# A change to a kernel

A Trainium2 kernel in Tile. Each change is traced through the code before it is run; then its result is given, and at the end why.

## The inputs

From the reference program:

~~~python
kernel_name = 'mk_seq_preln_d1_jaxref_r8_f338ad'
_drawn_inputs = setup_inputs
def setup_inputs(seed: int=0):
    np.random.seed(seed)
    _w = jnp.asarray
    def _L0_attn_setup():
        import jax, jax.numpy as jnp
        import numpy as np
        B, S, E, H, D = (4, 256, 128, 16, 64)
        def _large_negative_number(dtype):
            return jnp.asarray(-0.7 * jnp.finfo(dtype).max, dtype=dtype)
        key = jax.random.key(seed)
        k1, k2, k3 = jax.random.split(key, 3)
        x = jax.random.normal(k1, (B, S, E), dtype=jnp.float32)
        qkv_w = jax.random.normal(k2, (E, H, 3 * D), dtype=jnp.float32) * (1.0 / np.sqrt(E))
        qkv_b = jnp.zeros((H, 3 * D), dtype=jnp.float32)
        out_w = jax.random.normal(k3, (H, D, E), dtype=jnp.float32) * (1.0 / np.sqrt(H * D))
        out_b = jnp.zeros((E,), dtype=jnp.float32)
        return {'x': x, 'qkv_w': qkv_w, 'qkv_b': qkv_b, 'out_w': out_w, 'out_b': out_b}
    _L0_attn_in = _L0_attn_setup()
    def _L0_ffn_setup():
        import jax, jax.numpy as jnp
        import numpy as np
        TOP_K = 2
        def _ffn(x, gw, uw, dw):
            return jax.nn.silu(x @ gw.T) * (x @ uw.T) @ dw.T
        key = jax.random.key(seed)
        ks = jax.random.split(key, 8)
        w = lambda k, shape: jax.random.normal(k, shape, jnp.float32) * 0.02
        return dict(x=jax.random.normal(ks[0], (4, 256, 128), jnp.float32), gate_w=w(ks[1], (8, 128)), expert_gate=w(ks[2], (8, 352, 128)), expert_up=w(ks[3], (8, 352, 128)), expert_down=w(ks[4], (8, 128, 352)), shared_gate=w(ks[5], (352, 128)), shared_up=w(ks[6], (352, 128)), shared_down=w(ks[7], (128, 352)))
    _L0_ffn_in = _L0_ffn_setup()
    _d = {'L0_attn_x': _L0_attn_in['x'], 'L0_attn_qkv_w': _L0_attn_in['qkv_w'], 'L0_attn_qkv_b': _L0_attn_in['qkv_b'], 'L0_attn_out_w': _L0_attn_in['out_w'], 'L0_attn_out_b': _L0_attn_in['out_b'], 'L0_ffn_gate_w': _L0_ffn_in['gate_w'], 'L0_ffn_expert_gate': _L0_ffn_in['expert_gate'], 'L0_ffn_expert_up': _L0_ffn_in['expert_up'], 'L0_ffn_expert_down': _L0_ffn_in['expert_down'], 'L0_ffn_shared_gate': _L0_ffn_in['shared_gate'], 'L0_ffn_shared_up': _L0_ffn_in['shared_up'], 'L0_ffn_shared_down': _L0_ffn_in['shared_down']}
    _x0 = _d['L0_attn_x']
    _d['L0_attn_x'] = jax.random.normal(jax.random.fold_in(jax.random.key(seed), 1), (1, 2048, 128), dtype=_x0.dtype)
    del _x0
    return _d
def setup_inputs(seed=0):
    import zlib
    import numpy as np
    out = dict(_drawn_inputs(seed))
    spreads = {'L0_attn_qkv_b': (0.0, 0.1), 'L0_attn_out_b': (0.0, 0.1)}
    factors = {'L0_ffn_gate_w': 8.0,
     'L0_ffn_expert_gate': 8.0,
     'L0_ffn_expert_up': 8.0,
     'L0_ffn_expert_down': 8.0,
     'L0_ffn_shared_gate': 5.962,
     'L0_ffn_shared_up': 5.923,
     'L0_ffn_shared_down': 5.963}
    for name, (base, spread) in spreads.items():
        noise = np.random.default_rng([zlib.crc32(name.encode()), seed]).standard_normal(out[name].shape)
        drawn = base * np.exp(spread * noise) if base else spread * noise
        out[name] = jnp.asarray(drawn.astype(out[name].dtype))
    for name, factor in factors.items():
        out[name] = (out[name] * factor).astype(out[name].dtype)
    return out
~~~

## The kernel

This version passes the check below.

~~~python
from contextlib import ExitStack
import concourse.bass as bass
import concourse.tile as tile
from concourse import mybir
from concourse._compat import with_exitstack
from concourse.bass import ts
from concourse.masks import make_identity
F32 = mybir.dt.float32
F32R = mybir.dt.float32r
BF16 = mybir.dt.bfloat16
AF = mybir.ActivationFunctionType
ALU = mybir.AluOpType
AX = mybir.AxisListType
P = 128
W = 512
F32_MAX = 3.4028234663852886e38
MASKED = -0.7 * F32_MAX
LN_EPS = 1e-5
@with_exitstack
def attention_then_moe(
    ctx: ExitStack,
    tc: tile.TileContext,
    x: bass.AP,
    qkv_w: bass.AP,
    qk_b: bass.AP,
    v_b: bass.AP,
    out_w: bass.AP,
    out_b: bass.AP,
    gate_w: bass.AP,
    w_gate: bass.AP,
    w_up: bass.AP,
    w_down: bass.AP,
    out: bass.AP,
):
    nc = tc.nc
    _, S, E = x.shape
    _, _, H, D = qkv_w.shape
    F, NX, _ = w_down.shape
    NE = NX - 1
    NT = S // P
    NP = H // 2
    NG = S // W
    NB = W // P
    SCALE = 1.0 / D**0.5
    FCH = [(f0, min(P, F - f0)) for f0 in range(0, F, P)]
    NFC = len(FCH)
    x2 = x.rearrange("b (t p) e -> p (b t) e", p=P)
    out2 = out.rearrange("b (t p) e -> p (b t) e", p=P)
    const = ctx.enter_context(tc.tile_pool(name="const", bufs=1))
    small = ctx.enter_context(tc.tile_pool(name="small", bufs=3))
    xr = const.tile([P, NT, E], F32, name="xr")
    for g in range(NG):
        nc.sync.dma_start(xr[:, ts(g, NB), :], x2[:, ts(g, NB), :])
    bqk = const.tile([P, 2, NP], F32, name="bqk")
    wo = const.tile([P, NP, E], F32, name="wo")
    gwT = const.tile([E, NE], F32, name="gwT")
    bvT = const.tile([P, NP], F32, name="bvT")
    ob = const.tile([P, E], F32, name="ob")
    nc.scalar.preload_act_table_set("natural_log_exp_and_others")
    ident = const.tile([P, P], F32, name="ident")
    make_identity(nc, ident)
    ones = const.tile([P, D], F32, name="ones")
    nc.vector.memset(ones, 1.0)
    mask = const.tile([P, W], F32, name="mask")
    nc.gpsimd.memset(mask, 0.0)
    nc.gpsimd.affine_select(
        out=mask[:, W - P :],
        in_=mask[:, W - P :],
        compare_op=ALU.is_ge,
        fill=MASKED,
        base=0,
        pattern=[[-1, P]],
        channel_multiplier=1,
    )
    enum = const.tile([P, NB, NE], F32, name="enum")
    for e in range(NE):
        nc.gpsimd.memset(enum[:, :, e : e + 1], float(e - NE))
    comb = const.tile([P, NT, NE], F32, name="comb")
    psum = ctx.enter_context(tc.tile_pool(name="psum", bufs=2, space=bass.MemoryType.PSUM))
    def bank(name):
        return psum.tile([P, W], F32, tag="m", name=name)
    def layernorm(g, tag, norm):
        stats = small.tile([P, NB, 6], F32, tag="stats", name=f"stats_{tag}{g}")
        mv = small.tile([P, NB, 2], F32, tag="mv", name=f"mv_{tag}{g}")
        for t in range(NB):
            nc.vector.bn_stats(stats[:, t, :], xr[:, NB * g + t, :])
        for t in range(NB):
            nc.vector.bn_aggr(mv[:, t, :], stats[:, t, :])
        ve = small.tile([P, NB], F32, tag="ve", name=f"ve_{tag}{g}")
        nc.vector.tensor_scalar_add(ve, mv[:, :, 1], LN_EPS)
        rstd = small.tile([P, NB], F32, tag="rstd", name=f"rstd_{tag}{g}")
        nc.scalar.activation(rstd, ve, AF.Ln)
        nc.scalar.activation(rstd, rstd, AF.Exp, scale=-0.5)
        fix = small.tile([P, NB], F32, tag="fix", name=f"fix_{tag}{g}")
        nc.vector.tensor_mul(fix, rstd, rstd)
        nc.vector.tensor_mul(fix, fix, ve)
        nc.vector.tensor_scalar(fix, fix, -0.5, 1.5, ALU.mult, ALU.add)
        nc.vector.tensor_mul(rstd, rstd, fix)
        xn = norm.tile([P, NB, E], F32, tag="aT", name=f"xn_{tag}{g}", bufs=3)
        for t in range(NB):
            nc.vector.tensor_scalar(
                xn[:, t, :],
                xr[:, NB * g + t, :],
                mv[:, t, 0:1],
                rstd[:, t : t + 1],
                ALU.subtract,
                ALU.mult,
            )
        return xn
    def transposed(g, xn, tag):
        pt = bank(f"pt_{tag}{g}")
        for t in range(NB):
            nc.tensor.transpose(pt[:, ts(t, P)], xn[:, t, :], ident)
        return pt
    def route(g, zT):
        def t8(tag):
            return small.tile([P, NB, NE], F32, tag=tag, name=f"{tag}_{g}")
        def t1(tag):
            return small.tile([P, NB], F32, tag=tag, name=f"{tag}_{g}")
        def wide(t):
            return t.unsqueeze(2).to_broadcast([P, NB, NE])
        pr = bank(f"pr_{g}")
        for t in range(NB):
            nc.tensor.matmul(
                pr[:, ts(t, NE)], zT[:, ts(NB * g + t, P)], gwT, start=True, stop=True
            )
        lg = t8("lg")
        nc.vector.tensor_copy(lg.rearrange("p t e -> p (t e)"), pr[:, : NB * NE])
        def first_best(logits, k):
            best = t1(f"best{k}")
            nc.vector.tensor_reduce(best, logits, AX.X, ALU.max)
            eq = t8(f"eq{k}")
            nc.vector.tensor_tensor(eq, logits, wide(best), ALU.is_equal)
            nc.vector.tensor_mul(eq, eq, enum)
            low = t1(f"low{k}")
            nc.vector.tensor_reduce(low, eq, AX.X, ALU.min)
            hot = t8(f"hot{k}")
            nc.vector.tensor_tensor(hot, enum, wide(low), ALU.is_equal)
            return best, hot
        best, hot1 = first_best(lg, 1)
        rest = t8("rest")
        nc.vector.scalar_tensor_tensor(rest, hot1, -0.9 * F32_MAX, lg, ALU.mult, ALU.add)
        _, hot2 = first_best(rest, 2)
        nc.vector.tensor_add(hot1, hot1, hot2)
        pe = t8("pe")
        nc.vector.tensor_sub(pe, lg, wide(best))
        nc.scalar.activation(pe, pe, AF.Exp)
        tot = t1("tot")
        nc.vector.tensor_reduce(tot, pe, AX.X, ALU.add)
        nc.vector.reciprocal(tot, tot)
        nc.vector.tensor_mul(pe, pe, wide(tot))
        nc.vector.tensor_mul(pe, pe, hot1)
        top = t1("top")
        nc.vector.tensor_reduce(top, pe, AX.X, ALU.add)
        nc.vector.tensor_scalar_add(top, top, 1e-20)
        nc.vector.reciprocal(top, top)
        nc.vector.tensor_mul(comb[:, ts(g, NB), :], pe, wide(top))
    at = ExitStack()
    pool = at.enter_context(tc.tile_pool(name="attn", bufs=2))
    psp = at.enter_context(tc.tile_pool(name="psp", bufs=2, space=bass.MemoryType.PSUM))
    once = at.enter_context(tc.tile_pool(name="once", bufs=1))
    QD = 4
    raws, whls = {}, {}
    def load_w(q):
        raws[q] = pool.tile([E, 3, QD, D], F32, tag="wq", name=f"wq_{q}")
        nc.scalar.dma_start(raws[q], qkv_w[:, :, ts(q, QD), :])
    def split_w(q, engs):
        raw = raws.pop(q)
        t = pool.tile([E, 2, 3, QD, D], F32R, tag="whl", name=f"whl_{q}")
        engs[0](t[:, 0], raw)
        engs[1](t[:, 1], raw, t[:, 0].bitcast(F32))
        whls[q] = t
    load_w(0)
    nc.scalar.dma_start(bqk, qk_b)
    load_w(1)
    nc.sync.dma_start(wo, out_w.rearrange("(j two) d e -> (two d) j e", two=2))
    nc.sync.dma_start(bvT, v_b)
    nc.sync.dma_start(ob, out_b.partition_broadcast(P))
    nc.sync.dma_start(gwT, gate_w)
    xh = once.tile([E, S], F32R, name="xh")
    xl = once.tile([E, S], F32R, name="xl")
    Q = 32
    negs = []
    for r in range(2):
        neg = once.tile([P, NB, Q + 1], F32, name=f"neg{r}")
        nc.vector.memset(neg, 0.0)
        negs.append(neg)
    NK = 2 * NG - 1
    kts = []
    for r in range(NK):
        kt = once.tile([P, 4, W], F32R, name=f"kt{r}")
        for sl in (1, 3):
            nc.scalar.activation(
                kt[D : D + 1, sl, :], mask[D : D + 1, :], AF.Exp, scale=0.0
            )
        kts.append(kt)
    steps = [(j, g) for j in range(NP) for g in range(NG)]
    qts, vts = {}, {}
    made, maxed = set(), set()
    def kt_of(j, g):
        return kts[(j * NG + g) % NK]
    act = nc.scalar.activation
    up, dn = slice(0, D), slice(D, 2 * D)
    def qk_parts(s, which):
        j, g = steps[s]
        held = {}
        def low(dst, rows, hi):
            nc.vector.scalar_tensor_tensor(
                dst,
                held["pq"][rows],
                bqk[rows, which, j : j + 1],
                hi.bitcast(F32),
                ALU.add,
                ALU.subtract,
            )
        def high(dst, rows):
            act(dst, held["pq"][rows], AF.Identity, bias=bqk[rows, which, j : j + 1])
        def first():
            w = whls[2 * j // QD]
            hs = slice(2 * j % QD, 2 * j % QD + 2)
            cols = ts(g, W)
            pq = held["pq"] = bank(f"pq_{s}_{which}")
            nc.tensor.matmul(pq, w[:, 0, which, hs, :], xh[:, cols], start=True, stop=False)
            nc.tensor.matmul(pq, w[:, 0, which, hs, :], xl[:, cols], start=False, stop=False)
            nc.tensor.matmul(pq, w[:, 1, which, hs, :], xh[:, cols], start=False, stop=True)
            if which == 0:
                qts[s] = pool.tile([P, 4, W], F32R, tag="qt", name=f"qt_{s}", bufs=4)
            t = held["t"] = qts[s] if which == 0 else kt_of(j, g)
            high(t[up, 0, :], up)
            low(t[dn, 0, :] if which == 0 else t[up, 1, :], up, t[up, 0, :])
        def second():
            t = held["t"]
            high(t[dn, 2, :], dn)
            low(t[up, 2, :] if which == 0 else t[up, 3, :], dn, t[dn, 2, :])
        def third():
            t = held["t"]
            if which == 0:
                high(t[up, 1, :], up)
                high(t[up, 3, :], dn)
            else:
                high(t[dn, 0, :], up)
                high(t[up, 2, :], dn)
            made.add((s, which))
        return [(first, 571, 663), (second, 571, 663), (third, 1142, 0)]
    def v_parts(q, g):
        def half(i):
            if i == 0:
                vts[q, g] = pool.tile([P, NB, QD * D], F32, tag="vt", name=f"vt_{q}_{g}", bufs=6)
            vt, w = vts[q, g], whls[q]
            pv = bank(f"pv_{q}_{g}_{i}").rearrange("p (t c) -> p t c", t=2)
            for t in range(2):
                tok = ts(NB * g + 2 * i + t, P)
                nc.tensor.matmul(pv[:, t, :], xh[:, tok], w[:, 0, 2], start=True, stop=False)
                nc.tensor.matmul(pv[:, t, :], xh[:, tok], w[:, 1, 2], start=False, stop=False)
                nc.tensor.matmul(pv[:, t, :], xl[:, tok], w[:, 0, 2], start=False, stop=True)
            nc.scalar.copy(vt[:, 2 * i : 2 * i + 2, :], pv)
            made.add((q, g, i))
        return [(lambda i=i: half(i), 478, 0) for i in range(2)]
    mxs = {}
    def max_unit(s, b, c):
        j, g = steps[s]
        if (b, c) == (0, 0):
            mxs[s] = small.tile([P, 2, NB, NG], F32, tag="mx", name=f"mx_{s}")
        mx = mxs[s]
        last = c == g
        cw = (b + 1) * P if last else W
        for h in range(2):
            rows = slice(h * D, (h + 1) * D)
            sc = psp.tile([P, W], F32, tag="sm", name=f"sm_{s}_{b}_{c}_{h}")
            nc.tensor.matmul(
                sc[:, :cw],
                qts[s][rows, 2 * h, ts(b, P)],
                kt_of(j, c)[rows, 2 * h, :cw],
                start=True,
                stop=True,
            )
            m = mx[:, h, b, c : c + 1]
            if last:
                junk = pool.tile([P, W], BF16, tag="junk", name=f"junk_{s}_{b}_{h}")
                nc.vector.tensor_tensor_reduce(
                    out=junk[:, :cw],
                    in0=sc[:, :cw],
                    in1=mask[:, W - cw :],
                    scale=1.0,
                    scalar=-F32_MAX,
                    op0=ALU.add,
                    op1=ALU.max,
                    accum_out=m,
                )
            else:
                nc.vector.tensor_reduce(m, sc, AX.X, ALU.max)
    def max_parts(s):
        j, g = steps[s]
        def done():
            neg = negs[s % 2]
            nc.vector.tensor_reduce(
                neg[:, :, 0 : Q + 1 : Q],
                mxs.pop(s)[:, :, :, : g + 1].rearrange("p h b c -> p b h c"),
                AX.X,
                ALU.max,
                negate=True,
            )
        def turn():
            neg = negs[s % 2]
            pm = bank(f"pm_{s}")
            for b in range(NB):
                nc.tensor.transpose(pm[: Q + 1, ts(b, P)], neg[:, b, :], ident)
            for h in range(2):
                nc.scalar.copy(qts[s][D : D + 1, 2 * h + 1, :], pm[Q * h : Q * h + 1, :])
            maxed.add(s)
        return [(done, 0, 100), (turn, 956, 0)]
    accs, probs, avs = {}, {}, {}
    def order_of(g):
        return [NB * g + t for t in range(NB)] + list(range(NB * g))
    def scores(s, i):
        j, g = steps[s]
        kb = order_of(g)[i]
        q0 = max(0, kb - NB * g) * P
        kt, kc = kt_of(j, kb // NB), ts(kb % NB, P)
        qt = qts[s]
        p = pool.tile(
            [P, 2, W], F32, tag="acc" if i == 0 else "p", name=f"p_{s}_{i}", bufs=2 if i == 0 else 4
        )
        for h in range(2):
            st = psp.tile([P, W], F32, tag="st", name=f"st_{s}_{i}_{h}")
            nc.tensor.matmul(
                st[:, q0:], kt[:, 2 * h, kc], qt[:, 2 * h, q0:], start=True, stop=False
            )
            nc.tensor.matmul(
                st[:, q0:],
                kt[: D + 1, 2 * h + 1, kc],
                qt[: D + 1, 2 * h + 1, q0:],
                start=False,
                stop=True,
            )
            nc.scalar.activation(p[:, h, q0:], st[:, q0:], AF.Exp, scale=SCALE)
        if kb >= NB * g:
            d = p[:, :, q0 : q0 + P]
            nc.gpsimd.affine_select(
                out=d,
                in_=d,
                compare_op=ALU.is_ge,
                fill=0.0,
                base=0,
                pattern=[[0, 2], [1, P]],
                channel_multiplier=-1,
            )
        probs[s, i] = p
        if i == 0:
            accs[s] = p
    def times_v(s, i):
        j, g = steps[s]
        kb = order_of(g)[i]
        n = len(order_of(g))
        q0 = max(0, kb - NB * g) * P
        if i == 0:
            avs[s] = psp.tile([P, W], F32, tag="av", name=f"av_{s}")
        av, p = avs[s], probs.pop((s, i))
        vt = vts[2 * j // QD, kb // NB]
        for h in range(2):
            c0 = (2 * j % QD + h) * D
            nc.tensor.matmul(
                av[h * D : (h + 1) * D, q0:],
                vt[:, kb % NB, c0 : c0 + D],
                p[:, h, q0:],
                start=(i == 0),
                stop=(i == n - 1),
            )
        if i > 0:
            acc = accs[s]
            nc.gpsimd.tensor_add(acc[:, 0, q0:], acc[:, 0, q0:], p[:, 0, q0:])
            eng = nc.gpsimd if i % 2 and i < n - 2 else nc.vector
            eng.tensor_add(acc[:, 1, q0:], acc[:, 1, q0:], p[:, 1, q0:])
    def end_parts(s):
        j, g = steps[s]
        held = {}
        def total():
            acc = accs.pop(s)
            bc = held["bc"] = bank(f"bc_{s}")
            for h in range(2):
                nc.tensor.matmul(
                    bc[h * D : (h + 1) * D, :], ones, acc[:, h, :], start=True, stop=True
                )
            r = held["r"] = pool.tile([P, W], F32, tag="aT", name=f"r_{s}", bufs=3)
            act(r, bc, AF.Ln)
            act(r, r, AF.Exp, scale=-1.0)
        def divide():
            bc, r = held["bc"], held["r"]
            u = pool.tile([P, W], F32, tag="u", name=f"u_{s}", bufs=1)
            nc.vector.tensor_mul(u, bc, r)
            nc.vector.scalar_tensor_tensor(u, u, 2.0, r, ALU.subtract, ALU.mult)
            aT = held["aT"] = pool.tile([P, W], F32, tag="aT", name=f"aT_{s}", bufs=3)
            nc.vector.scalar_tensor_tensor(aT, avs.pop(s), -1.0, u, ALU.mult, ALU.mult)
        def project():
            aT = held["aT"]
            po = bank(f"po_{s}")
            for b in range(NB):
                nc.tensor.matmul(
                    po[:, ts(b, P)], aT[:, ts(b, P)], wo[:, j, :], start=True, stop=True
                )
            nc.vector.tensor_add(
                xr[:, ts(g, NB), :], xr[:, ts(g, NB), :], po.rearrange("p (b e) -> p b e", b=NB)
            )
        return [(total, 998, 0), (divide, 0, 1850), (project, 0, 602)]
    def tokens(g):
        xn = layernorm(g, "a", pool)
        pt = transposed(g, xn, "a")
        nc.scalar.copy(xh[:, ts(g, W)], pt)
        nc.vector.tensor_sub(xl[:, ts(g, W)], pt, xh[:, ts(g, W)].bitcast(F32))
    def bias():
        pb = bank("pb")
        for j in range(NP):
            if j % 4 == 0:
                bvw = pool.tile([P, 4, P], F32, tag="aT", name=f"bvw_{j}", bufs=3)
                nc.vector.tensor_copy(bvw, bvT[:, j : j + 4].unsqueeze(2).to_broadcast([P, 4, P]))
            nc.tensor.matmul(
                pb[:, :E], bvw[:, j % 4, :], wo[:, j, :], start=(j == 0), stop=(j == NP - 1)
            )
        nc.vector.tensor_add(ob, ob, pb[:, :E])
        for g in range(NG):
            nc.gpsimd.tensor_add(
                xr[:, ts(g, NB), :], xr[:, ts(g, NB), :], ob.unsqueeze(1).to_broadcast([P, NB, E])
            )
    def at_once(parts):
        for f, _, _ in parts:
            f()
    slots = [(s, i) for s, (j, g) in enumerate(steps) for i in range(NB * (g + 1))]
    LAG = 2
    first = {}
    for t, (s, i) in enumerate(slots):
        first.setdefault(s, t)
    LEAD = 18.0
    units = [(s, b, c) for s, (j, g) in enumerate(steps) for b in range(NB) for c in range(g + 1)]
    unit_slot, k, done_m, done_s = {}, 0, 0.0, 0.0
    unit_at = {}
    for t in range(-1, len(slots)):
        lead = 2.5 if t < 0 else min(LEAD, 8 + 0.5 * t)
        while k < len(units):
            s, b, c = units[k]
            w = (b + 1) / NB if c == steps[s][1] else 1.0
            if done_m + w > done_s + lead + 1e-6:
                break
            done_m += w
            unit_slot[units[k]] = t
            unit_at.setdefault(t, []).append(units[k])
            k += 1
        if t >= 0:
            i = slots[t][1]
            done_s += (NB - i) / NB if i < NB else 1.0
    assert k == len(units)
    work = []
    def plan(t, parts):
        work.append((t, len(work), parts))
    for s, (j, g) in enumerate(steps):
        t0 = min(unit_slot[s, 0, 0], first[s])
        tl = unit_slot[s, NB - 1, g]
        if t0 >= 0 and (j, g) not in ((0, 0), (0, 1)):
            plan(t0 - 4, [*qk_parts(s, 0), *qk_parts(s, 1)])
        if tl >= 0:
            plan(tl + 1, max_parts(s))
        if 2 * j % QD == 0 and (j, g) not in ((0, 0), (0, 1)):
            plan(first[s] - 5 if g < 2 else max(first[s] - 8, first[s - g] + 3), v_parts(2 * j // QD, g))
        plan(first[s] + NB * (g + 1) - 1 + LAG + 1, end_parts(s))
    for q in range(1, H // QD):
        t = first[NG * (q - 1) * QD // 2]
        engs = (nc.gpsimd.tensor_copy, nc.gpsimd.tensor_sub)
        plan(t + 8, [(lambda q=q: split_w(q, engs), 0, 0)])
        if q + 1 < H // QD:
            plan(t + 9, [(lambda q=q: load_w(q + 1), 0, 0)])
    for g in range(2, NG):
        plan(-99, [(lambda g=g: tokens(g), 478, 3000)])
    plan(2, [(bias, 0, 1200)])
    work.sort(key=lambda w: (w[0], w[1]))
    tokens(0)
    split_w(0, (nc.scalar.copy, nc.vector.tensor_sub))
    at_once(qk_parts(0, 0) + qk_parts(0, 1))
    for u in unit_at.get(-1, []):
        max_unit(*u)
    at_once(max_parts(0))
    at_once(v_parts(0, 0))
    tokens(1)
    at_once(qk_parts(1, 0) + qk_parts(1, 1))
    at_once(v_parts(0, 1))
    A_ROOM, V_ROOM = 1200, 1500
    queue = []
    def run_next():
        f, ca, cv = queue.pop(0)
        f()
        return ca, cv
    def ensure(ready):
        while not ready():
            if not queue:
                queue.extend(work.pop(0)[2])
            run_next()
    for t in range(len(slots) + LAG + 12):
        if t < len(slots):
            s, i = slots[t]
            ensure(lambda: s in maxed)
            scores(s, i)
        a_room, v_room = A_ROOM, V_ROOM
        for u in unit_at.get(t, []):
            ensure(lambda: (u[0], 0) in made and (u[0], 1) in made)
            max_unit(*u)
        while work and work[0][0] <= t:
            queue.extend(work.pop(0)[2])
        while queue:
            _, ca, cv = queue[0]
            if (ca > a_room or cv > v_room) and (a_room, v_room) != (A_ROOM, V_ROOM):
                break
            run_next()
            a_room, v_room = a_room - ca, v_room - cv
        if 0 <= t - LAG < len(slots):
            s, i = slots[t - LAG]
            j, g = steps[s]
            ensure(lambda: (2 * j // QD, order_of(g)[i] // NB, 1) in made)
            times_v(s, i)
    assert not work and not queue
    at.close()
    ffn = ctx.enter_context(tc.tile_pool(name="ffn", bufs=2))
    psf = ctx.enter_context(tc.tile_pool(name="psf", bufs=2, space=bass.MemoryType.PSUM))
    wst = ctx.enter_context(tc.tile_pool(name="wst", bufs=2))
    zT = ffn.tile([E, S], F32, name="zT", bufs=1)
    zh = ffn.tile([E, S], F32R, name="zh", bufs=1)
    zl = ffn.tile([E, S], F32R, name="zl", bufs=1)
    for g in range(NG):
        xn = layernorm(g, "m", ffn)
        pt = transposed(g, xn, "m")
        cols = ts(g, W)
        nc.scalar.copy(zT[:, cols], pt)
        nc.scalar.copy(zh[:, cols], pt)
        nc.vector.tensor_sub(zl[:, cols], pt, zh[:, cols].bitcast(F32))
        route(g, zT)
    def weights(e):
        raw = wst.tile([E, 2, F], F32, tag="raw", name=f"raw_{e}")
        nc.sync.dma_start(raw[:, 0, :], w_gate[:, e, :])
        nc.sync.dma_start(raw[:, 1, :], w_up[:, e, :])
        wd = wst.tile([P, NFC, E], F32, tag="wd", name=f"wd_{e}")
        for c, (f0, fn) in enumerate(FCH):
            nc.sync.dma_start(wd[:fn, c, :], w_down[f0 : f0 + fn, e, :])
        eh = wst.tile([E, 2, F], F32R, tag="eh", name=f"eh_{e}")
        el = wst.tile([E, 2, F], F32R, tag="el", name=f"el_{e}")
        nc.gpsimd.tensor_copy(eh, raw)
        nc.gpsimd.tensor_sub(el, raw, eh.bitcast(F32))
        return eh, el, wd
    def hidden(g, e, eh, el):
        h = ffn.tile([P, NFC, W], F32, tag="h", name=f"h_{g}_{e}")
        cols = ts(g, W)
        for c, (f0, fn) in enumerate(FCH):
            pgu = []
            for k in range(2):
                pk = psf.tile([P, W], F32, tag=f"pgu{k}", name=f"pgu{k}_{g}_{e}_{c}")
                wgh, wgl = eh[:, k, f0 : f0 + fn], el[:, k, f0 : f0 + fn]
                nc.tensor.matmul(pk[:fn], wgh, zh[:, cols], start=True, stop=False)
                nc.tensor.matmul(pk[:fn], wgh, zl[:, cols], start=False, stop=False)
                nc.tensor.matmul(pk[:fn], wgl, zh[:, cols], start=False, stop=True)
                pgu.append(pk)
            sg = ffn.tile([P, W], F32, tag="sg", name=f"sg_{g}_{e}_{c}", bufs=3)
            nc.scalar.activation(sg[:fn], pgu[0][:fn], AF.Silu)
            nc.vector.tensor_mul(h[:fn, c, :], sg[:fn], pgu[1][:fn])
        return h
    def down(g, e, h, wd):
        py = psf.tile([P, NB, E], F32, tag="py", name=f"py_{g}_{e}")
        for t in range(NB):
            for c, (f0, fn) in enumerate(FCH):
                nc.tensor.matmul(
                    py[:, t, :],
                    h[:fn, c, ts(t, P)],
                    wd[:fn, c, :],
                    start=(c == 0),
                    stop=(c == NFC - 1),
                )
        if e == NE:
            nc.vector.tensor_add(xr[:, ts(g, NB), :], xr[:, ts(g, NB), :], py)
        else:
            for t in range(NB):
                b = NB * g + t
                nc.vector.scalar_tensor_tensor(
                    xr[:, b, :], py[:, t, :], comb[:, b, e : e + 1], xr[:, b, :], ALU.mult, ALU.add
                )
    experts = [NE, *range(NE)]
    order = [(e, g) for e in experts for g in range(NG)]
    held = None
    ws = {experts[0]: weights(experts[0])}
    for n, (e, g) in enumerate([*order, (None, None)]):
        now = None
        if e is not None:
            if g == 0:
                k = experts.index(e)
                if k + 1 < NX:
                    ws[experts[k + 1]] = weights(experts[k + 1])
            eh, el, wd = ws[e]
            now = (g, e, hidden(g, e, eh, el), wd)
        if held is not None:
            down(*held)
            if held[1] == experts[-1]:
                hg = held[0]
                nc.sync.dma_start(out2[:, ts(hg, NB), :], xr[:, ts(hg, NB), :])
        held = now
def _laid_out(a):
    import numpy as _np
    E, H, D3 = a["L0_attn_qkv_w"].shape
    D = D3 // 3
    b = a["L0_attn_qkv_b"].reshape(H // 2, 2, 3, D)
    def with_shared(experts, shared):
        return _np.concatenate([a[experts], a[shared][None]])
    return {
        "x": a["L0_attn_x"],
        "qkv_w": a["L0_attn_qkv_w"].reshape(E, H, 3, D).transpose(0, 2, 1, 3),
        "qk_b": b[:, :, :2].transpose(1, 3, 2, 0).reshape(2 * D, 2, H // 2),
        "v_b": b[:, :, 2].transpose(1, 2, 0).reshape(2 * D, H // 2),
        "out_w": a["L0_attn_out_w"],
        "out_b": a["L0_attn_out_b"],
        "gate_w": a["L0_ffn_gate_w"].transpose(1, 0),
        "w_gate": with_shared("L0_ffn_expert_gate", "L0_ffn_shared_gate").transpose(2, 0, 1),
        "w_up": with_shared("L0_ffn_expert_up", "L0_ffn_shared_up").transpose(2, 0, 1),
        "w_down": with_shared("L0_ffn_expert_down", "L0_ffn_shared_down").transpose(2, 0, 1),
    }
_OUTS = [((1, 2048, 128), "float32")]
def kernel(**inputs):
    import numpy as _np
    import concourse.bacc as _bacc
    import concourse.tile as _tile
    from concourse import mybir as _mybir
    from concourse.bass_utils import run_bass_kernel_spmd as _run
    nc = _bacc.Bacc("TRN2", target_bir_lowering=False, num_devices=1)
    arrays, args = {}, []
    for name, a in _laid_out({k: _np.asarray(v) for k, v in inputs.items()}).items():
        a = _np.ascontiguousarray(a)
        arrays[f"in_{name}_dram"] = a
        args.append(
            nc.dram_tensor(
                f"in_{name}_dram", a.shape, _mybir.dt.from_np(a.dtype), kind="ExternalInput"
            ).ap()
        )
    for i, (shape, dtype) in enumerate(_OUTS):
        dt = _mybir.dt.from_np(_np.dtype(dtype))
        args.append(nc.dram_tensor(f"out_{i}_dram", shape, dt, kind="ExternalOutput").ap())
    with _tile.TileContext(nc) as tc:
        attention_then_moe(tc, *args)
    r = _run(nc, [arrays], core_ids=[0])
    got = tuple(r.results[0][f"out_{i}_dram"] for i in range(len(_OUTS)))
    return got[0]
~~~

## The check

Each version is built for the chip and then run in the instruction-level simulator with its race detector on. The run must end, and the outputs must be finite and agree with the reference within bounds. A version can fail by a data race, a semaphore race, a deadlock, NaN or inf, wrong values, a read of memory that it has not written, or a refusal by the build. The simulator fills memory that was never written with NaN and refuses most reads of bytes that still belong to an earlier tile. Tile gives a tile its slot at its first write; tiles of one tag take their slots in the order in which the code first writes them, while other ready work may be reordered; a deadlock over slots is found when the kernel is built. The race detector takes semaphore waits and drains, with what follows from them, as order. Queue order serves between TensorE's matmuls and transposes, except in the row-tile case below; on another engine it does not order a compute instruction's write after an earlier compute instruction's read, whatever the distance. It also counts as data races, when nothing orders them, two engines on one PSUM bank and 32-partition quadrant, reads included; two matmuls from different row tiles of one tiling mode into one bank and quadrant; and two Pool instructions in which different Q7 cores both read or both write the same 16 partitions, the cores being counted from each operand's start partition. A wait on an engine's compute instruction covers its earlier compute instructions. Most reads of SBUF or PSUM bytes last written under another tensor's name are refused, padding included.

## Change 1, to the kernel above

~~~diff
--- before.py
+++ after.py
@@ -162,17 +162,18 @@
     QD = 4
     raws, whls = {}, {}
     def load_w(q):
-        raws[q] = pool.tile([E, 3, QD, D], F32, tag="wq", name=f"wq_{q}")
+        raws[q] = pool.tile([E, 3, QD, D], F32, tag="wq", name=f"wq_{q}", bufs=1)
         nc.scalar.dma_start(raws[q], qkv_w[:, :, ts(q, QD), :])
     def split_w(q, engs):
         raw = raws.pop(q)
         t = pool.tile([E, 2, 3, QD, D], F32R, tag="whl", name=f"whl_{q}")
-        engs[0](t[:, 0], raw)
-        engs[1](t[:, 1], raw, t[:, 0].bitcast(F32))
         whls[q] = t
+        return [lambda i=i: piece(raw, t, i, engs) for i in range(3)]
+    def piece(raw, t, i, engs):
+        engs[0](t[:, 0, i], raw[:, i])
+        engs[1](t[:, 1, i], raw[:, i], t[:, 0, i].bitcast(F32))
     load_w(0)
     nc.scalar.dma_start(bqk, qk_b)
-    load_w(1)
     nc.sync.dma_start(wo, out_w.rearrange("(j two) d e -> (two d) j e", two=2))
     nc.sync.dma_start(bvT, v_b)
     nc.sync.dma_start(ob, out_b.partition_broadcast(P))
@@ -311,7 +312,7 @@
         return [(done, 0, 100), (turn, 956, 0)]
     accs, probs, avs = {}, {}, {}
     def order_of(g):
-        return [NB * g + t for t in range(NB)] + list(range(NB * g))
+        return [k for t in range(NB) for k in (NB * g + t, *range(t * g, (t + 1) * g))]
     def scores(s, i):
         j, g = steps[s]
         kb = order_of(g)[i]
@@ -319,7 +320,7 @@
         kt, kc = kt_of(j, kb // NB), ts(kb % NB, P)
         qt = qts[s]
         p = pool.tile(
-            [P, 2, W], F32, tag="acc" if i == 0 else "p", name=f"p_{s}_{i}", bufs=2 if i == 0 else 4
+            [P, 2, W], F32, tag="acc" if i == 0 else "p", name=f"p_{s}_{i}", bufs=3 if i == 0 else 5
         )
         for h in range(2):
             st = psp.tile([P, W], F32, tag="st", name=f"st_{s}_{i}_{h}")
@@ -355,7 +356,7 @@
         q0 = max(0, kb - NB * g) * P
         if i == 0:
             avs[s] = psp.tile([P, W], F32, tag="av", name=f"av_{s}")
-        av, p = avs[s], probs.pop((s, i))
+        av, p = avs[s], probs[s, i]
         vt = vts[2 * j // QD, kb // NB]
         for h in range(2):
             c0 = (2 * j % QD + h) * D
@@ -366,11 +367,21 @@
                 start=(i == 0),
                 stop=(i == n - 1),
             )
+    def add_up(s, i):
+        g = steps[s][1]
+        q0 = max(0, order_of(g)[i] - NB * g) * P
+        p = probs.pop((s, i))
         if i > 0:
             acc = accs[s]
-            nc.gpsimd.tensor_add(acc[:, 0, q0:], acc[:, 0, q0:], p[:, 0, q0:])
-            eng = nc.gpsimd if i % 2 and i < n - 2 else nc.vector
-            eng.tensor_add(acc[:, 1, q0:], acc[:, 1, q0:], p[:, 1, q0:])
+            af, pf = (x.rearrange("p h q -> p (h q)") for x in (acc, p))
+            cut = W + CUT
+            for eng, a0, a1 in (
+                (nc.gpsimd, q0, W),
+                (nc.gpsimd, W + q0, max(W + q0, cut)),
+                (nc.vector, max(W + q0, cut), 2 * W),
+            ):
+                if a0 < a1:
+                    eng.tensor_add(af[:, a0:a1], af[:, a0:a1], pf[:, a0:a1])
     def end_parts(s):
         j, g = steps[s]
         held = {}
@@ -426,9 +437,14 @@
             f()
     slots = [(s, i) for s, (j, g) in enumerate(steps) for i in range(NB * (g + 1))]
     LAG = 2
+    CUT = 128
     first = {}
     for t, (s, i) in enumerate(slots):
         first.setdefault(s, t)
+    def share(s, i):
+        g = steps[s][1]
+        d = order_of(g)[i] - NB * g
+        return (NB - d) / NB if d >= 0 else 1.0
     LEAD = 18.0
     units = [(s, b, c) for s, (j, g) in enumerate(steps) for b in range(NB) for c in range(g + 1)]
     unit_slot, k, done_m, done_s = {}, 0, 0.0, 0.0
@@ -445,9 +461,13 @@
             unit_at.setdefault(t, []).append(units[k])
             k += 1
         if t >= 0:
-            i = slots[t][1]
-            done_s += (NB - i) / NB if i < NB else 1.0
+            done_s += share(*slots[t])
     assert k == len(units)
+    pieces = {}
+    def split_part(q, i):
+        if i == 0:
+            pieces[q] = split_w(q, (nc.gpsimd.tensor_copy, nc.gpsimd.tensor_sub))
+        pieces[q][i]()
     work = []
     def plan(t, parts):
         work.append((t, len(work), parts))
@@ -460,19 +480,21 @@
             plan(tl + 1, max_parts(s))
         if 2 * j % QD == 0 and (j, g) not in ((0, 0), (0, 1)):
             plan(first[s] - 5 if g < 2 else max(first[s] - 8, first[s - g] + 3), v_parts(2 * j // QD, g))
-        plan(first[s] + NB * (g + 1) - 1 + LAG + 1, end_parts(s))
+        plan(first[s] + NB * (g + 1) - 1 + LAG + 2, end_parts(s))
     for q in range(1, H // QD):
         t = first[NG * (q - 1) * QD // 2]
-        engs = (nc.gpsimd.tensor_copy, nc.gpsimd.tensor_sub)
-        plan(t + 8, [(lambda q=q: split_w(q, engs), 0, 0)])
+        for i in range(3):
+            plan(t + 26 + 4 * i, [(lambda q=q, i=i: split_part(q, i), 0, 0)])
         if q + 1 < H // QD:
-            plan(t + 9, [(lambda q=q: load_w(q + 1), 0, 0)])
+            plan(t + 36, [(lambda q=q: load_w(q + 1), 0, 0)])
     for g in range(2, NG):
         plan(-99, [(lambda g=g: tokens(g), 478, 3000)])
     plan(2, [(bias, 0, 1200)])
     work.sort(key=lambda w: (w[0], w[1]))
     tokens(0)
-    split_w(0, (nc.scalar.copy, nc.vector.tensor_sub))
+    for f in split_w(0, (nc.scalar.copy, nc.vector.tensor_sub)):
+        f()
+    load_w(1)
     at_once(qk_parts(0, 0) + qk_parts(0, 1))
     for u in unit_at.get(-1, []):
         max_unit(*u)
@@ -514,6 +536,8 @@
             j, g = steps[s]
             ensure(lambda: (2 * j // QD, order_of(g)[i] // NB, 1) in made)
             times_v(s, i)
+        if 0 <= t - LAG - 1 < len(slots):
+            add_up(*slots[t - LAG - 1])
     assert not work and not queue
     at.close()
     ffn = ctx.enter_context(tc.tile_pool(name="ffn", bufs=2))
@@ -635,7 +659,7 @@
     for i, (shape, dtype) in enumerate(_OUTS):
         dt = _mybir.dt.from_np(_np.dtype(dtype))
         args.append(nc.dram_tensor(f"out_{i}_dram", shape, dt, kind="ExternalOutput").ap())
-    with _tile.TileContext(nc) as tc:
+    with _tile.TileContext(nc, linearize=True) as tc:
         attention_then_moe(tc, *args)
     r = _run(nc, [arrays], core_ids=[0])
     got = tuple(r.results[0][f"out_{i}_dram"] for i in range(len(_OUTS)))
~~~

### Trace

1. The hunks in order.
   - `wq` goes from 2 slots to 1. `split_w` returns three pieces (`t[:, 0, i]`, `t[:, 1, i]`), and `load_w(1)` moves after `split_w(0)`.
   - `order_of` interleaves diagonal and earlier key blocks.
   - `acc` goes from 2 to 3 slots and `p` from 4 to 5.
   - The additions leave `times_v` for `add_up`, one slot later, cut at column 640 between Pool and Vector.
   - `share` replaces the slot weights.
   - Splits are planned at t+26, t+30 and t+34, the load at t+36, and `end_parts` one slot later.
   - `TileContext(nc, linearize=True)` applies to the whole kernel, FFN included.

2. Space, in bytes per partition.
   - const: 8192+64+4096+32+32+512+512+256+2048+128+512 = 16384.
   - attn: wq 3072, whl 12288, qt 32768, vt 24576, junk 2048, acc 12288, p 20480, aT 6144, u 2048, together 115712.
   - once: 16384 + 57344 + 2·544 = 74816.
   - small: (96+32+3·32+128+7·128+6·32)·3 = 4320.
   - The total is 211232, against about 208 KiB (about 212,800). It fits by about 1600 bytes. The Trainium skill on SBUF gives the usable size only as about 208 KiB, so a small doubt stays.

3. Is `order_of` complete? For g=3 it yields 12,0,1,2, 13,3,4,5, 14,6,7,8, 15,9,10,11, so every block appears once. For g=0 it is 0,1,2,3. The first block has q0=0, so `start=(i == 0)` covers all 512 columns of both 64-row halves. Later matmuls have start off and accumulate, as the Trainium skill on PSUM describes for set bits. For g≥1 the last block is full width.

4. Do the `add_up` ranges touch unwritten columns?
   - q0=0: Pool 0..512, Pool 512..640, Vector 640..1024.
   - q0=128: Pool 128..512, an empty range, Vector 640..1024.
   - q0=384: Pool 384..512, Vector 896..1024.

   Head 1 of `p` is written from 512+q0, so no unwritten column is read. All operands are F32 in SBUF, legal for Pool and Vector. The two Pool adds start on the same partition, so each core keeps its own 16. The Pool and Vector ranges are disjoint.

5. `p` and `acc` lifetimes. `scores` at t writes a `p`. `add_up(t-3)` comes at the end of the same iteration, so t-3..t are live: four of five slots. `acc` of step s is written by `add_up` until first[s+1]+2, and `total` is planned at first[s+1]+3. Could `ensure` run `total` earlier? Slots per j are 4+8+12+16=40. With f the start of (j,0), the maxima of 4j, 4j+1, 4j+2 and 4j+3 are, for j ≥ 1, planned at f-16, f-9, f+3 and f+21, while their scores start at f, f+4, f+12 and f+24. Each is due before it is needed, so `ensure` never reaches past the current time.

6. `av` has two slots, and `end_parts` is later. The tightest case is step 4j-1: its end is planned at f+3, and `av` of 4j+1 is first written at f+6. The queue runs as follows.
   - f: two parts of qk(4j+3). f+1: its third. f+2: two more. f+3: the last, 1142, which leaves 58.
   - f+4: `total` (998); `divide` (1850) does not fit.
   - f+5: `divide` runs at full room.

   The read at f+5 precedes the write at f+6. Work from f-13 drains by about f-5, so no backlog enters. In the first trips, `divide(0)` runs near t=11 and `av_2` is written at t=14. This closes.

7. K ring and `qt`. Step 4j+3 writes the `kt` of 4j-4. Its first unit needs done_s = start+2.5, so it falls at f+4 and its parts are planned at f. The last scores of (j-1,3) were issued at f-1. `qt` then holds 4j..4j+3, four slots. `vt` (q+1,2) at f+4 takes the slot of (q,0), last read at f+1. All hold.

8. Weights. For q=1 the pieces are planned at 26, 30 and 34 and `load_w(2)` at 36, so `wq_1` has been read before `wq_2` is written. `whl_1` is first needed well after 50. `load_w(1)` at the start follows all the `wq_0` readers. For q=3 the pieces run at 186..194, before the parts of step 24 near 216. No stale or missing weight here.

9. The `linearize=True` hunk. The name says that instructions keep the code's order; the flag's implementation is not printed. Under that reading, every tile's first write must come after the last access of the tile whose slot it takes. Steps 5 to 8 show that the attention tags counted there meet this. The FFN needs the same test.
   - `h` has two slots: `hidden` writes n+1 while n is held, and n-1 has already gone through `down`. Fine.
   - `raw`, `eh` and `el` of k+1 replace those of k-1, whose readers (the Pool copies and `hidden(3, ...)`) were issued earlier. Fine.

10. Does `wd` meet it? `wst` has `bufs=2`. The first `weights` fills wd of experts[0]. At (experts[0], g=0), `ws[experts[k + 1]] = weights(experts[k + 1])` fills that of experts[1]. Trips g=1..3 issue `down` for g=0..2, leaving held = (3, experts[0], h, wd). At n=4, (experts[1], g=0), the code runs in this order:
    - `weights(experts[2])`, whose `nc.sync.dma_start(wd[:fn, c, :], ...)` wants a third `wd`, so the slot of experts[0];
    - `hidden(0, experts[1], ...)`;
    - `down(*held)`, which still reads `wd` of experts[0] as the moving operand.

    The release of the old `wd` depends on `down`, which is later in the code than the DMA that needs the slot. Without the flag, ready work such as `hidden` and `down` can be scheduled past the blocked DMA. With one linear order, the DMA cannot be placed before the release, nor `down` before the DMA: a cycle. It recurs at each later expert up to k=7.

11. Could it escape? If the flag fixed only each engine's own order, the SP queue would wait for TensorE's `down`. TensorE's earlier `hidden(0, experts[1])` needs only weights already loaded, so there would be no cycle. The printed code does not settle which form applies.

12. Weighing. Arithmetic, ranges, attention slots and space all close, the space narrowly. The one order violation is `wd_{k+1}` written before `down` reads `wd_{k-1}` with two slots, and the linearized context removes the reordering that hid it. The forecast is a slot deadlock found at build, with the per-engine reading as the main way to a pass.

Verdict before the run: it deadlocks (chance of passing: 36 in 100).

### Result

The version deadlocked.

~~~text
DeadlockException: Deadlock detected!
Tile wd_1_9234 (needed by I-9235, InstDMACopy from kernel.py::563) is waiting for a slot of tag 'wd' of pool 'wst' (bufs=2); all of that tag's slots are held by wd_0_9045, wd_8_9034.
If the tiles on a line above must be live at the same time, raise bufs= for their tag or give some of them another tag.
  line 662, in kernel: with _tile.TileContext(nc, linearize=True) as tc:
~~~

## Trying a fix

Step 10 found it: `wd_1_9234` is the tile of experts[2], wanted at the first trip of experts[1]; `wd_8_9034` still awaits `down(*held)` for group 3, and `wd_0_9045` holds the other of two slots. Under `linearize=True` that `down` cannot pass the load. A third slot keeps the load early.

~~~diff
--- before.py
+++ after.py
@@ -559,5 +559,5 @@
         nc.sync.dma_start(raw[:, 0, :], w_gate[:, e, :])
         nc.sync.dma_start(raw[:, 1, :], w_up[:, e, :])
-        wd = wst.tile([P, NFC, E], F32, tag="wd", name=f"wd_{e}")
+        wd = wst.tile([P, NFC, E], F32, tag="wd", name=f"wd_{e}", bufs=3)
         for c, (f0, fn) in enumerate(FCH):
             nc.sync.dma_start(wd[:fn, c, :], w_down[f0 : f0 + fn, e, :])
~~~

With three slots the load for k+1 replaces `wd` of k-2, whose last `down` is coded in the first trip of k-1. The slot costs 1536 bytes; const, small, `ffn` and `wst` then total 91360, far below attention's peak. `raw`, `eh`, `el` and `h` need no third slot. The remaining risk is a race or wrong value hidden by the build failure; the attention ranges and lifetimes recount as sound. Chance of passing: 88 in 100.

The patched version passed the check.

The pass confirms that the slot cycle was the only thing that failed the check, and that the third `wd` fits. The patch cures the fault and keeps the early load and `linearize=True`; it gives up 1536 bytes per partition. Issuing `weights` after `down(*held)` would be another place to mend. The other hunks passed only together, and the patched version was not run on a chip.

## Why change 1 failed

A request for a reused slot must stand after the last use of the tile that holds it once Tile keeps code order. The rule rests on the flag's name and the message; the flag's code is not printed. The same FFN lines pass in the first kernel, whose context lacks the flag: there ready work, `hidden` and then `down`, could be ordered past the blocked DMA, which released the old tile.

On a chip. The build stops while the instructions are being ordered, so no program exists and nothing reaches a chip.

The trace in hindsight. Step 10 decided it, with the right tile, trip and pair. Recounted and holding: 211232 bytes, 40 slots per j, and the recurrence up to k=7. Steps 9 to 11 rested on the unprinted implementation of `linearize=True`; the message settles step 11's doubt, since per-engine order alone would leave no cycle. The pass of the patched version also settles step 2's doubt about space, and shows no second slot fault in attention. Step 6's claim that the backlog drains "by about f-5" was asserted, not counted. Step 7 gives f+1 as the last read of `vt` (q,0), which is wrong: in `order_of(3)` block 3 stands at index 5, slot f-11, so `times_v` reads that tile last at f-9. The write at f+4 is safe either way.

To carry over. When a change makes Tile keep code order, check every tag in the whole kernel, unchanged phases included: the request for a reused slot must stand after the last use of the tile that holds it, above all where a prefetch precedes a consumer held back by one trip.
